# A change to a kernel

A Trainium2 kernel in raw Bass. Each change is traced through the code before it is run; then its result is given, and at the end why.

## The kernel

This version passes the check below. Parts that the changes do not touch are left out, as marked.

~~~python
from contextlib import ExitStack
import concourse.bass as bass
from concourse import mybir
F32 = mybir.dt.float32
F32R = mybir.dt.float32r
ALU = mybir.AluOpType
ACT = mybir.ActivationFunctionType
AX = mybir.AxisListType
P = 128
BANK = 512
BLOCK_TILES = [2, 3, 3]
NB = len(BLOCK_TILES)
FIRST_TILE = [sum(BLOCK_TILES[:b]) for b in range(NB)]
FFN_ORDER = [1, 0, 2]
# ... lines 15 to 20 stand in the diff
            soft1=14, soft2=15, soft3=16, turn_r=18, copy_r=19)
def attention_experts(nc, x, ctx, g_xattn, g_ffn, wq, bq, wk, bk, wv, bv, w1, b1, w2, b2, wr, br, out):
    _, NTOK, D = x.shape
    _, NKEY, C = ctx.shape
    HID = wq.shape[1]
    E, _, H = w1.shape
    NT = NTOK // P
    FULL = NKEY // P
    TAIL = NKEY - FULL * P
    NC = FULL + 1
    CA = C + 1
    NG = -(-NC // TRANSPOSE_GROUP)
    UNITS = -(-NC // 2)
    HC = H // P
    FU = E * HC
    SCALE = float(HID) ** -0.5
    MAXN = max(BLOCK_TILES) * P
    assert D == P and HID == P and sum(BLOCK_TILES) == NT and TAIL > 0 and C == 96
    xv = x.rearrange("a (p t) d -> p (a t) d", t=NT)
    outv = out.rearrange("a (p t) d -> p (a t) d", t=NT)
    ctxv = ctx[0, 0:FULL * P, :].rearrange("(p j) c -> p j c", j=FULL)
    def group_chunks(g):
# ... lines 43 to 60 stand in the diff
        def sem(name):
            return stack.enter_context(nc.semaphore(name))
        raw = sb("raw", [P, NC, C])
        ctx_hi = sb("ctx_hi", [P, NC * CA], F32R)
        ctx_lo = sb("ctx_lo", [P, NC * C], F32R)
        ctxT_hi = sb("ctxT_hi", [P, NC * P], F32R)
        ctxT_lo = sb("ctxT_lo", [P, NC * P], F32R)
        ch = ctx_hi[:, :].rearrange("p (j c) -> p j c", c=CA)
        cl = ctx_lo[:, :].rearrange("p (j c) -> p j c", c=C)
        w1_hi = ctxT_hi[:, 0:E * H]
        w1_lo = ctxT_lo[:, 0:E * H]
        w2_hi = ctx_hi[:, 0:E * H].rearrange("p (e c d) -> p e c d", e=E, d=D)
        w2_lo = ctx_lo[:, 0:E * H].rearrange("p (e c d) -> p e c d", e=E, d=D)
        w_raw = sb("w_raw", [P, W_RING, 2, H])
        ident = sb("ident", [P, P])
        wq_sb = sb("wq_sb", [P, HID])
# ... lines 77 to 85 stand in the diff
        tanh_g = sb("tanh_g", [P, 2])
        minus_half = sb("minus_half", [P, NT])
        earlier = sb("earlier", [P, E, E])
# ... lines 89 to 93 left out
        veps = sb("veps", [P, 2, NT])
        rstd = sb("rstd", [P, 2, NT])
# ... lines 96 to 98 left out
        q_hi = sb("q_hi", [CA, NTOK], F32R)
        q_lo = sb("q_lo", [C, NTOK], F32R)
        pmax = sb("pmax", [P, NT, NMAX])
        nmax = sb("nmax", [P, NT])
# ... lines 103 to 108 stand in the diff
        xT_hi = sb("xT_hi", [P, NTOK], F32R)
        xT_lo = sb("xT_lo", [P, NTOK], F32R)
        lg = sb("lg", [P, NT, E])
# ... lines 112 to 126 left out
        r_b = sb("r_b", [P, 2, MAXN])
# ... lines 128 to 131 left out
        ps = stack.enter_context(nc.psum_tensor("ps", [P, 8, BANK], F32))
        SPAIR = [ps[:, 0:2, :], ps[:, 2:4, :]]
        MPAIR = ps[:, 4:6, :]
        UB = [ps[:, 6, :], ps[:, 7, :]]
        small_in, x_in, w_consts_in = sem("small_in"), sem("x_in"), sem("w_consts_in")
        ctx_in = [sem(f"ctx_in{g}") for g in range(NG)]
# ... lines 138 to 148 stand in the diff
        u_copied, projected, resid_ready, logits_ready, soft_in, exp_ready = sem("u_copied"), sem("projected"), sem("resid_ready"), sem("logits_ready"), sem("soft_in"), sem("exp_ready")
        xT_lo_ready, routed_ready, r_turned, r_copied = sem("xT_lo_ready"), sem("routed_ready"), sem("r_turned"), sem("r_copied")
        w_hi_ready, w_lo_ready = sem("w_hi_ready"), sem("w_lo_ready")
        h_made, h_ready, h_lo_ready, h_used = sem("h_made"), sem("h_ready"), sem("h_lo_ready"), sem("h_used")
        r_spread, r_b_ready, y_scaled, y_added = sem("r_spread"), sem("r_b_ready"), sem("y_scaled"), sem("y_added")
        y_turned, result_ready = sem("y_turned"), sem("result_ready")
        dve_step = sem("dve_step")
        def width(b):
            return BLOCK_TILES[b] * P
        def tiles(b):
# ... lines 159 to 179 stand in the diff
            sync.dma_start(tok[:, :, :], xv).then_inc(x_in, 16)
            for g in range(NG):
                js = group_chunks(g)
                whole = min(js[-1] + 1, FULL)
# ... lines 184 to 189 stand in the diff
                slot, landed = w_raw[:, e % W_RING, :, :], w_in[e % W_RING]
                sync.dma_start(slot[:, 0, :], w1[e]).then_inc(landed, 16)
                sync.dma_start(slot[:, 1, :].rearrange("p (c d) -> p c d", d=D),
                               w2[e].rearrange("(c p) d -> p c d", p=P)).then_inc(landed, 16)
            for k, b in enumerate(FFN_ORDER):
                sync.wait_ge(result_ready, k + 1)
                sync.dma_start(outv[:, tiles(b), :], result[:, tiles(b), :]).then_inc(out_done, 16)
            sync.wait_ge(out_done, 16 * NB)
        @block.gpsimd
        def _(pool):
            steps = [0]
            def step(ins):
                steps[0] += 1
                ins.then_inc(pool_step, 1)
                pool.wait_ge(pool_step, steps[0])
            step(nc.gpsimd.memset(ident[:, :], 0.0))
# ... lines 206 to 220 stand in the diff
                                    base=0, pattern=[[1, E], [-1, E]], channel_multiplier=0)
            for half in range(2):
                step(nc.gpsimd.affine_select(out=sel_f, in_=sel_f, compare_op=ALU.not_equal,
# ... lines 224 to 243 stand in the diff
                b = FFN_ORDER[k]
                if e:
                    pool.wait_ge(y_scaled, k * E + e + 1)
                    if e > 1:
                        pool.wait_ge(y_added, k * (E - 1) + e - 1)
                    nc.gpsimd.tensor_tensor(acc[:, span(b)], acc[:, span(b)], y_r[:, e % 2, 0:width(b)],
                                            ALU.add).then_inc(y_added, 1)
            for e in range(E):
                pool.wait_ge(w_hi_ready, e + 1)
                nc.gpsimd.tensor_tensor(w1_lo[:, e * H:(e + 1) * H], w_raw[:, e % W_RING, 0, :],
                                        w1_hi[:, e * H:(e + 1) * H].bitcast(F32), ALU.subtract)
                nc.gpsimd.tensor_tensor(w2_lo[:, e, :, :].rearrange("p c d -> p (c d)"),
# ... lines 256 to 293 stand in the diff
                nc.scalar.copy(xT[:, span(b)], UB[0][:, 0:width(b)]).then_inc(x_copied, 1)
# ... lines 295 to 320 stand in the diff
                    act.wait_ge(ex_used, (b + 1) * UNITS)
                    nc.scalar.copy(u_sb[:, 0:n], UB[b % 2][0:CA, 0:n]).then_inc(u_copied, 1)
                if i == POST["turn"]:
                    act.wait_ge(x_turned, NB + b + 1)
                    nc.scalar.copy(xT[:, span(b)], UB[b % 2][:, 0:n])
                    nc.scalar.copy(xT_hi[:, span(b)], UB[b % 2][:, 0:n]).then_inc(x_copied, 1)
                if i == POST["soft2"]:
                    act.wait_ge(soft_in, b + 1)
                    nc.scalar.activation(le[:, tiles(b), :], ld[:, tiles(b), :], ACT.Exp).then_inc(exp_ready, 1)
                if i == POST["copy_r"]:
                    act.wait_ge(r_turned, b + 1)
                    nc.scalar.copy(rT[:, span(b)], UB[b % 2][0:2 * E, 0:n]).then_inc(r_copied, 1)
            for b in range(NB):
                n = width(b)
                for i in range(UNITS):
# ... lines 336 to 341 stand in the diff
                    scores = SPAIR[u % 2][:, 0:len(js), 0:n]
                    nc.scalar.activation(ex_pair(ex, u % P_RING, js, n), scores, ACT.Exp)
                    nc.scalar.activation(ex_pair(ex_hi, u % P_RING, js, n), scores, ACT.Exp).then_inc(ex_ready, 1)
                    if b:
                        post(b - 1, i)
            for k, b in enumerate(FFN_ORDER):
# ... lines 348 to 362 stand in the diff
                    nc.scalar.activation(hid(ex, u, n), src, ACT.Relu, bias=cols[:, i:i + 1])
                    nc.scalar.activation(hid(ex_hi, u, n), src, ACT.Relu, bias=cols[:, i:i + 1]).then_inc(h_ready, 1)
                    if k == 0:
                        post(NB - 1, i)
        @block.vector
        def _(dve):
            steps = [0]
            def step(ins):
                steps[0] += 1
                ins.then_inc(dve_step, 1)
                dve.wait_ge(dve_step, steps[0])
            def statistics(which, b):
                for t in range(BLOCK_TILES[b]):
                    last = nc.vector.bn_stats(stats[:, which, FIRST_TILE[b] + t, :], tok[:, FIRST_TILE[b] + t, :])
                step(last)
                for t in range(BLOCK_TILES[b]):
                    last = nc.vector.bn_aggr(mv[:, which, FIRST_TILE[b] + t, :], stats[:, which, FIRST_TILE[b] + t, :])
                step(last)
                nc.vector.tensor_scalar(veps[:, which, tiles(b)], mv[:, which, tiles(b), 1], EPS, None,
                                        ALU.add).then_inc(var_ready, 1)
            def normalize(which, b):
                dve.wait_ge(rstd_ready, which * NB + b + 1)
                for t in range(FIRST_TILE[b], FIRST_TILE[b] + BLOCK_TILES[b]):
# ... lines 386 to 414 stand in the diff
                                        negate=True).then_inc(nmax_ready, 1)
            def row_max(b):
# ... lines 417 to 448 stand in the diff
                bank = UB[b % 2]
                if i == POST["residual"]:
                    dve.wait_ge(projected, b + 1)
                    proj = bank[:, 0:nt * (HID + 1)].rearrange("p (t h) -> p t h", h=HID + 1)
                    step(nc.vector.reciprocal(rsum[:, ts], proj[:, :, HID]))
                    dve.wait_ge(tanh_ready, 1)
                    step(nc.vector.tensor_scalar(gsum[:, ts], rsum[:, ts], tanh_g[:, 0:1], None, ALU.mult))
                    for t in range(nt):
                        ft = FIRST_TILE[b] + t
# ... lines 458 to 462 left out
                if i == POST["normalize"]:
                    normalize(1, b)
                if i == POST["split"]:
                    dve.wait_ge(x_copied, NB + b + 1)
                    nc.vector.tensor_tensor(xT_lo[:, span(b)], xT[:, span(b)], xT_hi[:, span(b)].bitcast(F32),
# ... lines 468 to 474 stand in the diff
                    nc.vector.tensor_tensor(ld[:, ts, :], lg[:, ts, :],
                                            lmax[:, ts].unsqueeze(2).to_broadcast([P, nt, E]),
                                            ALU.subtract).then_inc(soft_in, 1)
                    own = lg[:, ts, :].unsqueeze(3).to_broadcast([P, nt, E, E])
# ... lines 479 to 487 left out
                if i == POST["soft3"]:
# ... lines 489 to 496 left out
                    step(nc.vector.reciprocal(pinv[:, ts], psumw[:, ts]))
                    step(nc.vector.tensor_tensor(routed[:, ts, :], picked[:, ts, :],
                                                 pinv[:, ts].unsqueeze(2).to_broadcast([P, nt, E]), ALU.mult))
                    step(nc.vector.tensor_copy(r_hi[:, ts, :], routed[:, ts, :]))
# ... lines 501 to 532 stand in the diff
                dve.wait_ge(h_used, k * FU + (e + 1) * HC)
                dve.wait_ge(r_b_ready, k * E + e + 1)
                if e > 2 or (k and e > 0):
# ... lines 536 to 539 left out
                nc.vector.scalar_tensor_tensor(out=dst, in0=MPAIR[:, e % 2, 0:n],
                                               scalar=cols[:, E * HC + e:E * HC + e + 1],
                                               in1=r_b[:, e % 2, 0:n], op0=ALU.add, op1=ALU.mult).then_inc(y_scaled, 1)
            def finish_block(k):
                b = FFN_ORDER[k]
                dve.wait_ge(y_turned, k + 1)
                nt = BLOCK_TILES[b]
# ... lines 547 to 569 stand in the diff
                    if k == 0:
                        post(NB - 1, i)
            scale_output(NB - 1, E - 1)
            finish_block(NB - 1)
# ... lines 574 to 590 stand in the diff
                for t in range(BLOCK_TILES[b]):
                    last = nc.tensor.transpose(bank[:, t * P:(t + 1) * P], norm[:, FIRST_TILE[b] + t, :], ident[:, :])
# ... lines 593 to 599 stand in the diff
                pe.wait_ge(q_copied, b + 1)
# ... lines 601 to 620 stand in the diff
                    ft = FIRST_TILE[b] + t
                    last = nc.tensor.matmul(MPAIR[C:CA, 0, t * P:(t + 1) * P], nmax[:, ft:ft + 1], ident[:, :],
                                            start=True, stop=True)
                last.then_inc(max_row, 1)
            def q_chain(b):
                if b > 0:
                    pe.wait_ge(qk_copied, b)
# ... lines 628 to 653 stand in the diff
                n = width(b)
# ... lines 655 to 662 stand in the diff
                    dst = SPAIR[u % 2][:, k, 0:n]
                    keys = slice(j * P, (j + 1) * P)
                    nc.tensor.matmul(dst, ctxT_hi[0:CA, keys], q_hi[:, span(b)], start=True, stop=False)
                    nc.tensor.matmul(dst, ctxT_hi[0:C, keys], q_lo[:, span(b)], start=False, stop=False)
                    last = nc.tensor.matmul(dst, ctxT_lo[0:C, keys], q_hi[0:C, span(b)], start=False, stop=True)
                last.then_inc(scores_ready, 1)
            def values(b, i):
                u = b * UNITS + i
                n = width(b)
                js = unit_chunks(i)
                dst = UB[b % 2]
                pe.wait_ge(lo_ready, u + 1)
                if b == 0:
                    g = js[-1] // TRANSPOSE_GROUP
# ... lines 677 to 682 stand in the diff
                    nc.tensor.matmul(dst[0:CA, 0:n], ch[:, j, :], hi, start=(j == 0), stop=False)
                    nc.tensor.matmul(dst[0:C, 0:n], cl[:, j, :], hi, start=False, stop=False)
                    last = nc.tensor.matmul(dst[0:CA, 0:n], ch[:, j, :], lo, start=False, stop=(j == NC - 1))
                last.then_inc(ex_used, 1)
            def post(b, i):
                n, nt = width(b), BLOCK_TILES[b]
# ... lines 689 to 694 stand in the diff
                    last.then_inc(projected, 1)
                if i == POST["turn"]:
                    turn_x(1, b, bank)
                if i == POST["logits"]:
                    pe.wait_ge(x_copied, NB + b + 1)
                    for t in range(nt):
                        ft = FIRST_TILE[b] + t
                        last = nc.tensor.matmul(bank[:, t * E:(t + 1) * E], xT[:, ft * P:(ft + 1) * P], wr_sb[:, :],
                                                start=True, stop=True)
                    last.then_inc(logits_ready, 1)
                if i == POST["turn_r"]:
# ... lines 706 to 709 left out
                    last.then_inc(r_turned, 1)
# ... lines 711 to 722 left out
            def hidden(k, i):
# ... lines 724 to 726 left out
                if i % HC == 0:
# ... lines 728 to 733 left out
                    if k * E + e >= 1:
                        pe.wait_ge(r_b_ready, k * E + e)
                    nc.tensor.matmul(UB[1][:, 0:n], sel[:, e, :], rT[:, span(b)], start=True, stop=True).then_inc(r_spread, 1)
# ... lines 737 to 742 left out
                nc.tensor.matmul(dst, w1_lo[:, rows_], xT_hi[:, span(b)], start=False, stop=True).then_inc(h_made, 1)
            def expert_out(k, i):
                b, u = FFN_ORDER[k], k * FU + i
                n = width(b)
                e, c = divmod(i, HC)
                pe.wait_ge(h_lo_ready, u + 1)
                if c == 0 and k * E + e >= 2:
                    pe.wait_ge(y_scaled, k * E + e - 1)
                dst = MPAIR[:, e % 2, 0:n]
                hi, lo = hid(ex_hi, u, n), hid(ex_lo, u, n)
                nc.tensor.matmul(dst, w2_hi[:, e, c, :], hi, start=(c == 0), stop=False)
                nc.tensor.matmul(dst, w2_hi[:, e, c, :], lo, start=False, stop=False)
                nc.tensor.matmul(dst, w2_lo[:, e, c, :], hi, start=False, stop=(c == HC - 1)).then_inc(h_used, 1)
            def turn_output(k):
# ... lines 757 to 760 left out
                    pe.wait_ge(result_ready, k)
                for t in range(BLOCK_TILES[b]):
# ... lines 763 to 769 stand in the diff
                    if k == 0:
# ... lines 771 to 778 stand in the diff
        'L0_ffn_br']
_OUTS = [((1, 1024, 128), 'float32')]
# ... lines 781 to 798 left out
~~~

## The check

Each version is built for the chip and then run in the instruction-level simulator with its race detector on. The run must end, and the outputs must be finite and agree with the reference within bounds. A version can fail by a data race, a semaphore race, a deadlock, NaN or inf, wrong values, a read of memory that it has not written, or a refusal by the build. The simulator fills memory that was never written with NaN and refuses most reads of bytes that still belong to an earlier tile.

## Change 1, to the kernel above

~~~diff
--- before.py
+++ after.py
@@ -15,6 +15,8 @@
 TRANSPOSE_GROUP = 8
 LAG = 2
 P_RING = 3
+H_LAG = 3
+H_RING = 2 * P_RING
 W_RING = 2
 EPS = 1e-5
 POST = dict(u_copy=3, project=5, residual=6, normalize=8, turn=10, split=11, logits=13,
@@ -43,18 +45,19 @@
         return range(g * TRANSPOSE_GROUP, min((g + 1) * TRANSPOSE_GROUP, NC))
     def unit_chunks(i):
         return range(2 * i, min(2 * i + 2, NC))
-    def max_slots(b):
-        n, wide = BLOCK_TILES[b], NKEY // (2 * BANK)
-        last = NKEY - wide * 2 * BANK
-        assert last <= BANK
-        slots = [((t,), 2 * BANK * w, BANK, w) for w in range(wide) for t in range(n)]
-        slots += [(tuple(range(t, min(t + 2, n))), 2 * BANK * wide, last, wide) for t in range(0, n, 2)]
-        return slots
-    NMAX = NKEY // (2 * BANK) + 1
-    SLOTS = [max_slots(b) for b in range(NB)]
+    NMAX = -(-NKEY // BANK)
+    SLOTS = [[(t, w * BANK, min(BANK, NKEY - w * BANK), w) for w in range(NMAX) for t in range(n)]
+             for n in BLOCK_TILES]
     SLOTS_BEFORE = [sum(len(s) for s in SLOTS[:b]) for b in range(NB)]
-    FIRST_SLOT_UNIT = 1
     MAX_ROW_UNIT = UNITS - 2
+    def slots_at(b, i):
+        if b + 1 == NB or i >= MAX_ROW_UNIT - 2:
+            return []
+        n = len(SLOTS[b + 1])
+        return range(i * n // (MAX_ROW_UNIT - 2), (i + 1) * n // (MAX_ROW_UNIT - 2))
+    def split_unit(e):
+        last_chunk = ((e + 1) * H - 1) // C
+        return last_chunk // 2
     with ExitStack() as stack:
         def sb(name, shape, dt=F32):
             return stack.enter_context(nc.sbuf_tensor(name, shape, dt))
@@ -77,9 +80,10 @@
         wk_sb = sb("wk_sb", [CA, HID])
         wkT = sb("wkT", [HID, CA])
         wv_sb = sb("wv_sb", [CA, HID + 1])
-        NROW = E * HC + E + 1
+        NROW = E * HC + E
         rows = sb("rows", [NROW, P])
         cols = sb("cols", [P, NROW])
+        bq_sb = sb("bq_sb", [P, 1])
         wr_sb = sb("wr_sb", [P, E])
         br_sb = sb("br_sb", [P, E])
         gates = sb("gates", [P, 2])
@@ -103,6 +107,7 @@
         ex = sb("ex", [P, P_RING, 2 * MAXN])
         ex_hi = sb("ex_hi", [P, P_RING, 2 * MAXN], F32R)
         ex_lo = sb("ex_lo", [P, P_RING, 2 * MAXN], F32R)
+        ctxT_f = ex[:, :, :].rearrange("p r n -> p (r n)")
         u_sb = sb("u_sb", [CA, MAXN])
         rsum = sb("rsum", [P, NT])
         gsum = sb("gsum", [P, NT])
@@ -138,11 +143,13 @@
         w_in = [sem(f"w_in{r}") for r in range(W_RING)]
         out_done = sem("out_done")
         ident_ready, pad_zeroed, ones_ready, sel_ready, pool_step = sem("ident_ready"), sem("pad_zeroed"), sem("ones_ready"), sem("sel_ready"), sem("pool_step")
+        column_ready = sem("column_ready")
         small_turned, small_copied, tanh_ready = sem("small_turned"), sem("small_copied"), sem("tanh_ready")
+        rows_turned, rows_copied, psum_ones = sem("rows_turned"), sem("rows_copied"), sem("psum_ones")
         var_ready, rstd_ready, norm_ready = sem("var_ready"), sem("rstd_ready"), sem("norm_ready")
         x_turned, x_copied = sem("x_turned"), sem("x_copied")
         q_made, q_copied, qk_made, qk_copied, q_lo_ready = sem("q_made"), sem("q_copied"), sem("qk_made"), sem("qk_copied"), sem("q_lo_ready")
-        ctx_turned, ctxT_hi_ready, ctxT_lo_ready = sem("ctx_turned"), sem("ctxT_hi_ready"), sem("ctxT_lo_ready")
+        ctx_turned, ctxT_hi_ready, ctxT_f_ready, ctxT_lo_ready = sem("ctx_turned"), sem("ctxT_hi_ready"), sem("ctxT_f_ready"), sem("ctxT_lo_ready")
         ctx_hi_ready, ctx_lo_ready = sem("ctx_hi_ready"), sem("ctx_lo_ready")
         max_scores, max_reduced, nmax_ready, max_row, row_ready = sem("max_scores"), sem("max_reduced"), sem("nmax_ready"), sem("max_row"), sem("row_ready")
         scores_ready, ex_ready, lo_ready, ex_used = sem("scores_ready"), sem("ex_ready"), sem("lo_ready"), sem("ex_used")
@@ -159,21 +166,15 @@
             return slice(FIRST_TILE[b], FIRST_TILE[b] + BLOCK_TILES[b])
         def span(b):
             return slice(FIRST_TILE[b] * P, (FIRST_TILE[b] + BLOCK_TILES[b]) * P)
-        def max_pair(b, s):
-            return SPAIR[1] if b == 0 and s % 2 else MPAIR
-        def slots_at(b, i):
-            if b + 1 == NB:
-                return []
-            s = i - FIRST_SLOT_UNIT
-            return [s] if 0 <= s < len(SLOTS[b + 1]) else []
-        assert all(len(SLOTS[b + 1]) + FIRST_SLOT_UNIT < MAX_ROW_UNIT for b in range(NB - 1))
+        def flat(pair):
+            return pair.rearrange("p k n -> p (k n)")
         assert POST["copy_r"] < UNITS
         def bank_of_hidden(u):
             return ps[:, u % 4, :]
         def ex_pair(buf, slot, chunks, n):
             return buf[:, slot, 0:len(chunks) * n].rearrange("p (k n) -> p k n", n=n)
         def hid(buf, u, n):
-            return buf[:, u % P_RING, 0:n]
+            return buf[:, :, :].rearrange("p r n -> p (r n)")[:, (u % H_RING) * MAXN:(u % H_RING) * MAXN + n]
         block = stack.enter_context(nc.Block())
         @block.sync
         def _(sync):
@@ -184,6 +185,14 @@
                 sync.dma_start(raw[:, js[0]:whole, :], ctxv[:, js[0]:whole, :]).then_inc(ctx_in[g], 16)
             sync.wait_ge(pad_zeroed, 1)
             sync.dma_start(raw[0:TAIL, FULL, :], ctx[0, FULL * P:NKEY, :]).then_inc(ctx_in[NG - 1], 16)
+            sync.dma_start(wv_sb[0:C, 0:HID], wv).then_inc(w_consts_in, 16)
+            sync.dma_start(wv_sb[C:CA, 0:HID], bv.rearrange("(a h) -> a h", a=1)).then_inc(w_consts_in, 16)
+            sync.dma_start(wr_sb[:, :], wr).then_inc(w_consts_in, 16)
+            sync.dma_start(br_sb[:, :], br.rearrange("(a e) -> a e", a=1).partition_broadcast(P)).then_inc(w_consts_in, 16)
+            sync.dma_start(gates[:, 0:1], g_xattn.rearrange("(a e) -> a e", a=1).partition_broadcast(P)).then_inc(w_consts_in, 16)
+            sync.dma_start(gates[:, 1:2], g_ffn.rearrange("(a e) -> a e", a=1).partition_broadcast(P)).then_inc(w_consts_in, 16)
+            sync.dma_start(rows[0:E * HC, :], b1.rearrange("e (c p) -> (e c) p", p=P)).then_inc(w_consts_in, 16)
+            sync.dma_start(rows[E * HC:NROW, :], b2).then_inc(w_consts_in, 16)
             for e in range(E):
                 if e >= W_RING:
                     sync.wait_ge(w_lo_ready, e - W_RING + 1)
@@ -206,15 +215,41 @@
             nc.gpsimd.affine_select(out=ident[:, :], in_=ident[:, :], compare_op=ALU.not_equal, fill=1.0,
                                     base=0, pattern=[[-1, P]], channel_multiplier=1).then_inc(ident_ready, 1)
             nc.gpsimd.memset(raw[:, FULL, :], 0.0).then_inc(pad_zeroed, 1)
-            nc.gpsimd.memset(minus_half[:, :], -0.5)
-            step(nc.gpsimd.memset(wv_sb[:, HID:HID + 1], 0.0))
-            step(nc.gpsimd.memset(wv_sb[C:CA, HID:HID + 1], 1.0))
-            step(nc.gpsimd.memset(ctxT_hi[C:CA, 0:NKEY].bitcast(F32), 1.0))
+            step(nc.gpsimd.memset(minus_half[:, :], -0.5))
+            def inverse_deviation(k):
+                which, b = k // NB, k % NB
+                pool.wait_ge(var_ready, k + 1)
+                nc.gpsimd.tensor_tensor(rstd[:, which, tiles(b)], veps[:, which, tiles(b)],
+                                        minus_half[:, tiles(b)], ALU.pow).then_inc(rstd_ready, 1)
+            inverse_deviation(0)
+            last = (NG - 1) * TRANSPOSE_GROUP * P
+            pool.wait_ge(rstd_ready, 1)
+            step(nc.gpsimd.memset(ctxT_hi[C:CA, last:NKEY].bitcast(F32), 1.0))
             step(nc.gpsimd.memset(ctxT_hi[C:CA, NKEY:NC * P].bitcast(F32), 0.0))
             nc.gpsimd.memset(ch[:, 0:FULL, C].bitcast(F32), 1.0)
             step(nc.gpsimd.memset(ch[:, FULL, C:CA].bitcast(F32), 0.0))
             nc.gpsimd.memset(ch[0:TAIL, FULL, C:CA].bitcast(F32), 1.0).then_inc(ones_ready, 1)
             pool.wait_ge(ones_ready, 1)
+            for g in range(NG):
+                js = group_chunks(g)
+                w = len(js) * P
+                pool.wait_ge(ctxT_f_ready, g + 1)
+                nc.gpsimd.tensor_tensor(ctxT_lo[0:C, js[0] * P:js[0] * P + w],
+                                        ctxT_f[0:C, g % 2 * TRANSPOSE_GROUP * P:g % 2 * TRANSPOSE_GROUP * P + w],
+                                        ctxT_hi[0:C, js[0] * P:js[0] * P + w].bitcast(F32),
+                                        ALU.subtract).then_inc(ctxT_lo_ready, 1)
+                if g + 1 < NB:
+                    inverse_deviation(g + 1)
+            for g in range(NG):
+                js = group_chunks(g)
+                pool.wait_ge(ctx_hi_ready, g + 1)
+                nc.gpsimd.tensor_tensor(cl[:, js[0]:js[-1] + 1, :], raw[:, js[0]:js[-1] + 1, :],
+                                        ch[:, js[0]:js[-1] + 1, 0:C].bitcast(F32),
+                                        ALU.subtract).then_inc(ctx_lo_ready, 1)
+            pool.wait_ge(ctx_lo_ready, NG)
+            step(nc.gpsimd.memset(wv_sb[:, HID:HID + 1], 0.0))
+            nc.gpsimd.memset(wv_sb[C:CA, HID:HID + 1], 1.0).then_inc(column_ready, 1)
+            pool.wait_ge(column_ready, 1)
             nc.gpsimd.memset(earlier[:, :, :], 1.0)
             step(nc.gpsimd.memset(sel_f, 0.0))
             nc.gpsimd.affine_select(out=earlier[:, :, :], in_=earlier[:, :, :], compare_op=ALU.is_gt, fill=0.0,
@@ -224,20 +259,6 @@
                                              fill=1.0, base=-E * half, pattern=[[-1, E], [0, P]],
                                              channel_multiplier=1))
             nc.gpsimd.tensor_copy(sel[:, :, :], sel_f).then_inc(sel_ready, 1)
-            def inverse_deviation(k):
-                which, b = k // NB, k % NB
-                pool.wait_ge(var_ready, k + 1)
-                nc.gpsimd.tensor_tensor(rstd[:, which, tiles(b)], veps[:, which, tiles(b)],
-                                        minus_half[:, tiles(b)], ALU.pow).then_inc(rstd_ready, 1)
-            inverse_deviation(0)
-            for g in range(NG):
-                js = group_chunks(g)
-                pool.wait_ge(ctx_hi_ready, g + 1)
-                nc.gpsimd.tensor_tensor(cl[:, js[0]:js[-1] + 1, :], raw[:, js[0]:js[-1] + 1, :],
-                                        ch[:, js[0]:js[-1] + 1, 0:C].bitcast(F32),
-                                        ALU.subtract).then_inc(ctx_lo_ready, 1)
-                if g + 1 < NB:
-                    inverse_deviation(g + 1)
             for b in range(NB - 1):
                 inverse_deviation(NB + b)
             def add_output(k, e):
@@ -256,38 +277,35 @@
                                         w_raw[:, e % W_RING, 1, :],
                                         w2_hi[:, e, :, :].rearrange("p c d -> p (c d)").bitcast(F32),
                                         ALU.subtract).then_inc(w_lo_ready, 1)
-                if e == 1:
-                    inverse_deviation(2 * NB - 1)
-                if e >= 2:
-                    add_output(0, e - 2)
-            for e in range(E - 2, E):
-                add_output(0, e)
-            for k in range(1, NB):
+            inverse_deviation(2 * NB - 1)
+            for k in range(NB):
                 for e in range(E):
                     add_output(k, e)
         @block.scalar
         def _(act):
-            act.dma_start(rows[0:E * HC, :], b1.rearrange("e (c p) -> (e c) p", p=P)).then_inc(small_in, 16)
-            act.dma_start(rows[E * HC:E * HC + E, :], b2).then_inc(small_in, 16)
-            act.dma_start(rows[E * HC + E:NROW, :], bq.rearrange("(a h) -> a h", a=1)).then_inc(small_in, 16)
             act.dma_start(wk_sb[0:C, :], wk).then_inc(small_in, 16)
             act.dma_start(wk_sb[C:CA, :], bk.rearrange("(a h) -> a h", a=1)).then_inc(small_in, 16)
-            act.dma_start(wq_sb[:, :], wq).then_inc(w_consts_in, 16)
-            act.dma_start(wv_sb[0:C, 0:HID], wv).then_inc(w_consts_in, 16)
-            act.dma_start(wv_sb[C:CA, 0:HID], bv.rearrange("(a h) -> a h", a=1)).then_inc(w_consts_in, 16)
-            act.dma_start(wr_sb[:, :], wr).then_inc(w_consts_in, 16)
-            act.dma_start(br_sb[:, :], br.rearrange("(a e) -> a e", a=1).partition_broadcast(P)).then_inc(w_consts_in, 16)
-            act.dma_start(gates[:, 0:1], g_xattn.rearrange("(a e) -> a e", a=1).partition_broadcast(P)).then_inc(w_consts_in, 16)
-            act.dma_start(gates[:, 1:2], g_ffn.rearrange("(a e) -> a e", a=1).partition_broadcast(P)).then_inc(w_consts_in, 16)
+            act.dma_start(wq_sb[:, :], wq).then_inc(small_in, 16)
+            act.dma_start(bq_sb[:, :], bq.rearrange("(h a) -> h a", a=1)).then_inc(small_in, 16)
+            act.preload_act_table(ACT.Exp)
             act.wait_ge(small_turned, 1)
-            nc.scalar.copy(cols[:, :], UB[1][:, 0:NROW])
-            nc.scalar.copy(wkT[:, :], UB[1][:, 64:64 + CA]).then_inc(small_copied, 1)
+            nc.scalar.copy(wkT[:, :], UB[1][:, 0:CA]).then_inc(small_copied, 1)
+            def copy_ctxT(g):
+                js = group_chunks(g)
+                w = len(js) * P
+                rows_ = CA if g + 1 < NG else C
+                act.wait_ge(ctx_turned, g + 1)
+                if g == 0:
+                    act.wait_ge(psum_ones, 1)
+                nc.scalar.copy(ctxT_hi[0:rows_, js[0] * P:js[0] * P + w],
+                               flat(SPAIR[g % 2])[0:rows_, 0:w]).then_inc(ctxT_hi_ready, 1)
+                if g >= 2:
+                    act.wait_ge(ctxT_lo_ready, g - 1)
+                half = g % 2 * TRANSPOSE_GROUP * P
+                nc.scalar.copy(ctxT_f[0:C, half:half + w], flat(SPAIR[g % 2])[0:C, 0:w]).then_inc(ctxT_f_ready, 1)
             def copy_ctx(g):
                 js = group_chunks(g)
-                w = len(js) * P
-                act.wait_ge(ctx_turned, g + 1)
-                nc.scalar.copy(ctxT_hi[0:C, js[0] * P:js[0] * P + w],
-                               SPAIR[0].rearrange("p k n -> p (k n)")[0:C, 0:w]).then_inc(ctxT_hi_ready, 1)
+                act.wait_ge(ctx_in[g], 16 if js[-1] < FULL else 32)
                 nc.scalar.copy(ch[:, js[0]:js[-1] + 1, 0:C], raw[:, js[0]:js[-1] + 1, :]).then_inc(ctx_hi_ready, 1)
             def copy_x(b):
                 act.wait_ge(x_turned, b + 1)
@@ -295,26 +313,30 @@
             def copy_q(b):
                 act.wait_ge(q_made, b + 1)
                 nc.scalar.activation(qT[:, 0:width(b)], UB[1][:, 0:width(b)], ACT.Identity,
-                                     bias=cols[:, NROW - 1:NROW]).then_inc(q_copied, 1)
+                                     bias=bq_sb[:, :]).then_inc(q_copied, 1)
             def copy_qk(b):
                 act.wait_ge(qk_made, b + 1)
                 nc.scalar.activation(q_f[:, span(b)], UB[0][0:CA, 0:width(b)], ACT.Copy, scale=SCALE)
                 nc.scalar.activation(q_hi[:, span(b)], UB[0][0:CA, 0:width(b)], ACT.Copy,
                                      scale=SCALE).then_inc(qk_copied, 1)
-            copy_ctx(0)
+            copy_ctxT(0)
             copy_x(0)
             copy_q(0)
-            copy_ctx(1)
             copy_qk(0)
-            act.wait_ge(w_consts_in, 7 * 16)
-            nc.scalar.activation(tanh_g[:, :], gates[:, :], ACT.Tanh).then_inc(tanh_ready, 1)
+            copy_ctxT(1)
             for g in range(2, NG):
-                copy_ctx(g)
-                b = g - 3
+                copy_ctxT(g)
+                b = g - 2
                 if 1 <= b < NB:
                     copy_x(b)
                     copy_q(b)
                     copy_qk(b)
+            for g in range(NG):
+                copy_ctx(g)
+            act.wait_ge(w_consts_in, 8 * 16)
+            nc.scalar.activation(tanh_g[:, :], gates[:, :], ACT.Tanh).then_inc(tanh_ready, 1)
+            act.wait_ge(rows_turned, 1)
+            nc.scalar.copy(cols[:, :], UB[1][:, 0:NROW]).then_inc(rows_copied, 1)
             def post(b, i):
                 n = width(b)
                 if i == POST["u_copy"]:
@@ -336,6 +358,8 @@
                     u = b * UNITS + i
                     js = unit_chunks(i)
                     act.wait_ge(scores_ready, u + 1)
+                    if u == 0:
+                        act.wait_ge(ctxT_lo_ready, NG)
                     if u >= P_RING:
                         act.wait_ge(ex_used, u - P_RING + 1)
                         act.wait_ge(lo_ready, u - P_RING + 1)
@@ -348,15 +372,10 @@
                 n = width(b)
                 for i in range(FU):
                     u = k * FU + i
-                    if i % HC == 0:
-                        act.wait_ge(r_spread, k * E + i // HC + 1)
-                        if k * E + i // HC >= 2:
-                            act.wait_ge(y_scaled, k * E + i // HC - 1)
-                        nc.scalar.copy(r_b[:, (i // HC) % 2, 0:n], UB[1][:, 0:n]).then_inc(r_b_ready, 1)
                     act.wait_ge(h_made, u + 1)
-                    if u >= P_RING:
-                        act.wait_ge(h_used, u - P_RING + 1)
-                        act.wait_ge(h_lo_ready, u - P_RING + 1)
+                    if u >= H_RING:
+                        act.wait_ge(h_used, u - H_RING + 1)
+                        act.wait_ge(h_lo_ready, u - H_RING + 1)
                     else:
                         act.wait_ge(ex_used, NB * UNITS)
                     src = bank_of_hidden(u)[:, 0:n]
@@ -386,29 +405,15 @@
                     last = nc.vector.tensor_scalar(norm[:, t, :], tok[:, t, :], mv[:, which, t, 0:1],
                                                    rstd[:, which, t:t + 1], ALU.subtract, ALU.mult)
                 last.then_inc(norm_ready, 1)
-            def split_ctxT(g):
-                js = group_chunks(g)
-                w = len(js) * P
-                dve.wait_ge(ctxT_hi_ready, g + 1)
-                nc.vector.tensor_tensor(ctxT_lo[0:C, js[0] * P:js[0] * P + w],
-                                        SPAIR[0].rearrange("p k n -> p (k n)")[0:C, 0:w],
-                                        ctxT_hi[0:C, js[0] * P:js[0] * P + w].bitcast(F32),
-                                        ALU.subtract).then_inc(ctxT_lo_ready, 1)
             def split_q(b):
                 dve.wait_ge(qk_copied, b + 1)
                 nc.vector.tensor_tensor(q_lo[:, span(b)], q_f[0:C, span(b)], q_hi[0:C, span(b)].bitcast(F32),
                                         ALU.subtract).then_inc(q_lo_ready, 1)
             def reduce_max(b, s):
-                ts, _, w, place = SLOTS[b][s]
+                t, _, w, place = SLOTS[b][s]
                 dve.wait_ge(max_scores, SLOTS_BEFORE[b] + s + 1)
-                t0 = FIRST_TILE[b] + ts[0]
-                pair = max_pair(b, s)
-                if place < NMAX - 1:
-                    ins = nc.vector.tensor_reduce(pmax[:, t0, place:place + 1], pair[:, :, 0:w], AX.XY, ALU.max)
-                else:
-                    ins = nc.vector.tensor_reduce(pmax[:, t0:t0 + len(ts), place], pair[:, 0:len(ts), 0:w],
-                                                  AX.X, ALU.max)
-                ins.then_inc(max_reduced, 1)
+                nc.vector.tensor_reduce(pmax[:, FIRST_TILE[b] + t, place:place + 1], MPAIR[:, s % 2, 0:w], AX.X,
+                                        ALU.max).then_inc(max_reduced, 1)
             def finish_max(b):
                 dve.wait_ge(max_reduced, SLOTS_BEFORE[b] + len(SLOTS[b]))
                 nc.vector.tensor_reduce(nmax[:, tiles(b)], pmax[:, tiles(b), :], AX.X, ALU.max,
@@ -417,32 +422,21 @@
                 dve.wait_ge(max_row, b + 1)
                 nc.vector.tensor_tensor(q_hi[C:CA, span(b)], MPAIR[C:CA, 0, 0:width(b)], q_f[C:CA, span(b)],
                                         ALU.add).then_inc(row_ready, 1)
+            nc.vector.memset(flat(SPAIR[0])[C:CA, :], 1.0)
+            nc.vector.memset(flat(SPAIR[1])[C:CA, :], 1.0).then_inc(psum_ones, 1)
             dve.wait_ge(x_in, 16)
             statistics(0, 0)
-            split_ctxT(0)
             normalize(0, 0)
-            split_ctxT(1)
+            for b in range(1, NB):
+                statistics(0, b)
+                normalize(0, b)
             split_q(0)
-            first = SLOTS[0]
-            nb0 = BLOCK_TILES[0]
-            for g in range(1, NG):
-                if g > 1:
-                    split_ctxT(g)
-                if g < NB:
-                    statistics(0, g)
-                for s in range((g - 1) * nb0, g * nb0):
-                    reduce_max(0, s)
-                if g < NB:
-                    normalize(0, g)
-                b = g - 3
-                if 1 <= b < NB:
-                    split_q(b)
-            for s in range((NG - 1) * nb0, len(first)):
+            for s in range(len(SLOTS[0])):
                 reduce_max(0, s)
             finish_max(0)
-            for b in range(max(1, NG - 3), NB):
+            row_max(0)
+            for b in range(1, NB):
                 split_q(b)
-            row_max(0)
             def post(b, i):
                 n, ts = width(b), tiles(b)
                 nt = BLOCK_TILES[b]
@@ -468,7 +462,7 @@
                                             ALU.subtract).then_inc(xT_lo_ready, 1)
                 if i == POST["soft1"]:
                     dve.wait_ge(logits_ready, b + 1)
-                    dve.wait_ge(w_consts_in, 7 * 16)
+                    dve.wait_ge(w_consts_in, 8 * 16)
                     step(nc.vector.tensor_tensor(lg[:, ts, :], bank[:, 0:nt * E].rearrange("p (t e) -> p t e", e=E),
                                                  br_sb[:, :].unsqueeze(1).to_broadcast([P, nt, E]), ALU.add))
                     step(nc.vector.tensor_reduce(lmax[:, ts], lg[:, ts, :], AX.X, ALU.max))
@@ -501,32 +495,40 @@
                     nc.vector.tensor_copy(r_cat[:, ts, 0:E], r_hi[:, ts, :].bitcast(F32))
                     nc.vector.tensor_tensor(r_cat[:, ts, E:2 * E], routed[:, ts, :], r_hi[:, ts, :].bitcast(F32),
                                             ALU.subtract).then_inc(routed_ready, 1)
+            def round_weights(e):
+                dve.wait_ge(ex_used, (NB - 1) * UNITS + split_unit(e) + 1)
+                dve.wait_ge(w_in[e % W_RING], 32 * (e // W_RING + 1))
+                nc.vector.tensor_copy(w1_hi[:, e * H:(e + 1) * H], w_raw[:, e % W_RING, 0, :])
+                nc.vector.tensor_copy(w2_hi[:, e, :, :].rearrange("p c d -> p (c d)"),
+                                      w_raw[:, e % W_RING, 1, :]).then_inc(w_hi_ready, 1)
             for b in range(NB):
                 n = width(b)
                 for i in range(UNITS):
                     u = b * UNITS + i
                     js = unit_chunks(i)
+                    for s in slots_at(b, i):
+                        reduce_max(b + 1, s)
                     dve.wait_ge(ex_ready, u + 1)
                     if u >= P_RING:
                         dve.wait_ge(ex_used, u - P_RING + 1)
                     m = len(js) * n
                     nc.vector.tensor_tensor(ex_lo[:, u % P_RING, 0:m], ex[:, u % P_RING, 0:m],
                                             ex_hi[:, u % P_RING, 0:m].bitcast(F32), ALU.subtract).then_inc(lo_ready, 1)
-                    for s in slots_at(b, i):
-                        reduce_max(b + 1, s)
+                    for e in range(E):
+                        if b == NB - 1 and i == min(split_unit(e) + LAG + 2, UNITS - 1):
+                            round_weights(e)
                     if b + 1 < NB and i == MAX_ROW_UNIT - 1:
                         finish_max(b + 1)
                     if b + 1 < NB and i == MAX_ROW_UNIT:
                         row_max(b + 1)
                     if b:
                         post(b - 1, i)
-            def round_weights(e):
-                if e == 0:
-                    dve.wait_ge(ex_used, NB * UNITS)
-                dve.wait_ge(w_in[e % W_RING], 32 * (e // W_RING + 1))
-                nc.vector.tensor_copy(w1_hi[:, e * H:(e + 1) * H], w_raw[:, e % W_RING, 0, :])
-                nc.vector.tensor_copy(w2_hi[:, e, :, :].rearrange("p c d -> p (c d)"),
-                                      w_raw[:, e % W_RING, 1, :]).then_inc(w_hi_ready, 1)
+            def spread_row(k, e):
+                dve.wait_ge(r_spread, k * E + e + 1)
+                if k * E + e >= 2:
+                    dve.wait_ge(y_scaled, k * E + e - 1)
+                nc.vector.tensor_copy(r_b[:, e % 2, 0:width(FFN_ORDER[k])],
+                                      UB[1][:, 0:width(FFN_ORDER[k])]).then_inc(r_b_ready, 1)
             def scale_output(k, e):
                 b = FFN_ORDER[k]
                 n = width(b)
@@ -547,23 +549,21 @@
                 src = UB[0][:, 0:nt * P].rearrange("p (t d) -> p t d", d=P)
                 nc.vector.scalar_tensor_tensor(out=result[:, tiles(b), :], in0=src, scalar=tanh_g[:, 1:2],
                                                in1=tok[:, tiles(b), :], op0=ALU.mult, op1=ALU.add).then_inc(result_ready, 1)
-            round_weights(0)
-            round_weights(1)
             for k, b in enumerate(FFN_ORDER):
                 n = width(b)
                 for i in range(FU):
                     u = k * FU + i
                     e = i // HC
-                    if k == 0 and i % HC == 0 and 2 <= e + 1 < E:
-                        round_weights(e + 1)
+                    if i % HC == 0:
+                        spread_row(k, e)
                     dve.wait_ge(h_ready, u + 1)
-                    if u >= P_RING:
-                        dve.wait_ge(h_used, u - P_RING + 1)
+                    if u >= H_RING:
+                        dve.wait_ge(h_used, u - H_RING + 1)
                     nc.vector.tensor_tensor(hid(ex_lo, u, n), hid(ex, u, n), hid(ex_hi, u, n).bitcast(F32),
                                             ALU.subtract).then_inc(h_lo_ready, 1)
-                    if i % HC == LAG and e > 0:
+                    if i % HC == H_LAG and e > 0:
                         scale_output(k, e - 1)
-                    if i == LAG and k > 0:
+                    if i == H_LAG and k > 0:
                         scale_output(k - 1, E - 1)
                     if i == 2 * HC and k > 0:
                         finish_block(k - 1)
@@ -574,17 +574,15 @@
         @block.tensor
         def _(pe):
             pe.wait_ge(ident_ready, 1)
-            pe.wait_ge(small_in, 5 * 16)
-            nc.tensor.transpose(UB[1][:, 0:NROW], rows[:, :], ident[0:NROW, 0:NROW])
-            nc.tensor.transpose(UB[1][:, 64:64 + CA], wk_sb[:, :], ident[0:CA, 0:CA]).then_inc(small_turned, 1)
+            pe.wait_ge(small_in, 4 * 16)
+            nc.tensor.transpose(UB[1][:, 0:CA], wk_sb[:, :], ident[0:CA, 0:CA]).then_inc(small_turned, 1)
             def turn_ctx(g):
                 js = group_chunks(g)
                 pe.wait_ge(ctx_in[g], 16 if js[-1] < FULL else 32)
-                if g:
-                    pe.wait_ge(ctxT_lo_ready, g)
-                flat = SPAIR[0].rearrange("p k n -> p (k n)")
+                if g >= 2:
+                    pe.wait_ge(ctxT_f_ready, g - 1)
                 for k, j in enumerate(js):
-                    last = nc.tensor.transpose(flat[0:C, k * P:(k + 1) * P], raw[:, j, :], ident[:, :])
+                    last = nc.tensor.transpose(flat(SPAIR[g % 2])[0:C, k * P:(k + 1) * P], raw[:, j, :], ident[:, :])
                 last.then_inc(ctx_turned, 1)
             def turn_x(which, b, bank):
                 pe.wait_ge(norm_ready, which * NB + b + 1)
@@ -593,7 +591,6 @@
                 last.then_inc(x_turned, 1)
             def make_q(b):
                 pe.wait_ge(small_copied, 1)
-                pe.wait_ge(w_consts_in, 7 * 16)
                 pe.wait_ge(x_copied, b + 1)
                 nc.tensor.matmul(UB[1][:, 0:width(b)], wq_sb[:, :], xT[:, span(b)], start=True, stop=True).then_inc(q_made, 1)
             def make_qk(b):
@@ -601,20 +598,14 @@
                 nc.tensor.matmul(UB[0][0:CA, 0:width(b)], wkT[:, :], qT[:, 0:width(b)], start=True,
                                  stop=True).then_inc(qk_made, 1)
             def score_for_max(b, s):
-                ts, key0, w, place = SLOTS[b][s]
-                pair = max_pair(b, s)
-                if b == 0:
-                    if s >= 2:
-                        pe.wait_ge(max_reduced, s - 1)
-                else:
+                t, key, w, place = SLOTS[b][s]
+                ft = FIRST_TILE[b] + t
+                if s >= 2:
+                    pe.wait_ge(max_reduced, SLOTS_BEFORE[b] + s - 1)
+                elif b:
                     pe.wait_ge(row_ready, b)
-                    pe.wait_ge(max_reduced, SLOTS_BEFORE[b] + s)
-                for k in range(2 if place < NMAX - 1 else len(ts)):
-                    t = FIRST_TILE[b] + (ts[0] if place < NMAX - 1 else ts[k])
-                    key = key0 + (k * BANK if place < NMAX - 1 else 0)
-                    last = nc.tensor.matmul(pair[:, k, 0:w], q_hi[:, t * P:(t + 1) * P], ctxT_hi[0:CA, key:key + w],
-                                            start=True, stop=True)
-                last.then_inc(max_scores, 1)
+                nc.tensor.matmul(MPAIR[:, s % 2, 0:w], q_hi[:, ft * P:(ft + 1) * P], ctxT_hi[0:CA, key:key + w],
+                                 start=True, stop=True).then_inc(max_scores, 1)
             def turn_max(b):
                 pe.wait_ge(nmax_ready, b + 1)
                 for t in range(BLOCK_TILES[b]):
@@ -628,26 +619,25 @@
                 turn_x(0, b, UB[0])
                 make_q(b)
                 make_qk(b)
-            nb0 = BLOCK_TILES[0]
             turn_ctx(0)
-            turn_x(0, 0, UB[0])
-            make_q(0)
             turn_ctx(1)
-            make_qk(0)
+            q_chain(0)
             pe.wait_ge(qk_copied, 1)
-            for g in range(1, NG):
+            per_group = TRANSPOSE_GROUP * P // BANK * BLOCK_TILES[0]
+            for g in range(NG):
                 if g > 1:
                     turn_ctx(g)
-                if g == 1:
-                    pe.wait_ge(ones_ready, 1)
-                for s in range((g - 1) * nb0, g * nb0):
-                    score_for_max(0, s)
-                b = g - 3
+                b = g - 2
                 if 1 <= b < NB:
                     q_chain(b)
-            pe.wait_ge(ctxT_hi_ready, NG)
-            for s in range((NG - 1) * nb0, len(SLOTS[0])):
-                score_for_max(0, s)
+                pe.wait_ge(ctxT_hi_ready, g + 1)
+                if g == NG - 1:
+                    pe.wait_ge(ones_ready, 1)
+                for s in range(g * per_group, min((g + 1) * per_group, len(SLOTS[0]))):
+                    score_for_max(0, s)
+            pe.wait_ge(w_consts_in, 8 * 16)
+            pe.wait_ge(qk_copied, NB)
+            nc.tensor.transpose(UB[1][:, 0:NROW], rows[:, :], ident[0:NROW, 0:NROW]).then_inc(rows_turned, 1)
             turn_max(0)
             def scores(b, i):
                 u = b * UNITS + i
@@ -655,8 +645,10 @@
                 if i == 0:
                     pe.wait_ge(row_ready, b + 1)
                     pe.wait_ge(q_lo_ready, b + 1)
-                if u == 0:
-                    pe.wait_ge(ctxT_lo_ready, NG)
+                if b == 0:
+                    pe.wait_ge(ctxT_lo_ready, unit_chunks(i)[-1] // TRANSPOSE_GROUP + 1)
+                if u < 2:
+                    pe.wait_ge(ctxT_f_ready, NG)
                 if u >= 2:
                     pe.wait_ge(ex_ready, u - 1)
                 for k, j in enumerate(unit_chunks(i)):
@@ -677,6 +669,8 @@
                     pe.wait_ge(ctx_lo_ready, g + 1)
                 if i == 0 and b >= 2:
                     pe.wait_ge(r_copied, b - 1)
+                if i == 0 and b == 1:
+                    pe.wait_ge(rows_copied, 1)
                 for k, j in enumerate(js):
                     hi = ex_hi[:, u % P_RING, k * n:(k + 1) * n]
                     lo = ex_lo[:, u % P_RING, k * n:(k + 1) * n]
@@ -689,6 +683,7 @@
                 bank = UB[b % 2]
                 if i == POST["project"]:
                     pe.wait_ge(u_copied, b + 1)
+                    pe.wait_ge(column_ready, 1)
                     for t in range(nt):
                         last = nc.tensor.matmul(bank[:, t * (HID + 1):(t + 1) * (HID + 1)], u_sb[:, t * P:(t + 1) * P],
                                                 wv_sb[:, :], start=True, stop=True)
@@ -763,7 +758,7 @@
                     ft = FIRST_TILE[b] + t
                     last = nc.tensor.transpose(UB[0][:, t * P:(t + 1) * P], acc[:, ft * P:(ft + 1) * P], ident[:, :])
                 last.then_inc(y_turned, 1)
-            for v in range(NB * FU + LAG):
+            for v in range(NB * FU + H_LAG):
                 k, i = divmod(v, FU)
                 if k < NB:
                     hidden(k, i)
@@ -771,8 +766,8 @@
                         post(NB - 1, i)
                     if k > 0 and i == 2 * HC - 1:
                         turn_output(k - 1)
-                if v >= LAG:
-                    expert_out(*divmod(v - LAG, FU))
+                if v >= H_LAG:
+                    expert_out(*divmod(v - H_LAG, FU))
             turn_output(NB - 1)
 _INS = ['x', 'ctx_768', 'g_xattn', 'g_ffn', 'L0_xattn_Wq', 'L0_xattn_bq', 'L0_xattn_Wk', 'L0_xattn_bk',
         'L0_xattn_Wv', 'L0_xattn_bv', 'L0_ffn_W1', 'L0_ffn_b1', 'L0_ffn_W2', 'L0_ffn_b2', 'L0_ffn_Wr',
~~~

### Trace

1. Hunks in order.
- Constants: `H_LAG = 3`, `H_RING = 6`.
- Max slots: one tile by 512 keys each, `NMAX = ceil(NKEY/512)`. `slots_at` can give several per unit; `split_unit(e)` is new.
- Buffers: `bq_sb` is new, `NROW` loses one row, and `ctxT_f` aliases `ex`.
- Semaphores: `column_ready`, `rows_turned`, `rows_copied`, `psum_ones`, `ctxT_f_ready`.
- Helpers: `max_pair` is removed, `flat` is added, `hid` has six slots.
- Sync: eight constant DMAs on `w_consts_in`.
- Pool: `inverse_deviation(0)` moves first, pool makes `ctxT_lo`, and the column, `earlier` and `sel` work comes later. All weight splits precede `add_output`.
- Scalar: `small_in` has four DMAs. A table preload is added, `ctxT` gets two copies, `copy_ctx` moves later, `cols` is copied late, and `r_b` copies go away.
- Vector: ones are written into PSUM row 96, the prologue is reordered, `round_weights` moves into block 2, and `spread_row` is new.
- Tensor: `turn_ctx` alternates `SPAIR`, the rows transpose is late, and the waits change.

2. Sizes. `MAXN` is 384, so `ex` holds 3*768 = 2304 columns. `ctxT_f` needs 2*1024 = 2048 and `hid` needs 6*384 = 2304; both fit. `bq_sb` and `pmax` add only small per-partition storage.

3. Row 96 of `ctxT_hi`. Does every key column get its one? DVE fills both pairs at `[C:CA]`, then `psum_ones`. ACT waits on it at g = 0 and copies 97 rows for every group but the last. The transposes write partitions 0 to 95, exactly three quadrants, so they leave row 96 alone. The last group's row comes from the pool memsets, ones up to NKEY and zeros beyond. PE waits `ones_ready` at `g == NG - 1`, before the last slots.

4. Do the memset and the first transposes collide in a bank? Nothing orders them, but the quadrants differ (3 against 0 to 2). The Trainium skill's PSUM page states that accesses to different quadrants of one bank may coincide and measured them clean. Not a conflict.

5. `SPAIR` reuse. `turn_ctx(2)` waits `ctxT_f_ready` 1, which follows both ACT reads of group 0. Scores with `u < 2` wait `ctxT_f_ready` NG, so both pairs are drained before they are overwritten.

6. `ctxT_f` reuse. ACT at g = 2 waits `ctxT_lo_ready` 1, the pool's read of group 0's half; g = 3 waits 2. The first exponential into `ex` waits `ctxT_lo_ready` NG. Pool operands are all SBUF, so legal.

7. Prologue cycle? Pool does deviation 0 after `var_ready` 1. DVE normalizes block 0, and PE, having issued `turn_ctx(0)` and `turn_ctx(1)`, runs `q_chain(0)`. ACT does ctxT 0, x, q, qk, ctxT 1. Pool then handles group 0 and deviation 1, group 1 and deviation 2. DVE's three normalizations need no max scores, so it reaches `reduce_max(0, 0)`. At g = 3 PE turns group 3, then `q_chain(1)`; ACT has `copy_ctxT(3)` then `copy_x(1)`, the same order. g = 4 gives block 2. The queues advance.

8. Max slots, block 0: `per_group` is 2*2 = 4, and slots 4g to 4g+3 cover keys 1024g to 1024g+1023, whose copy is awaited by `ctxT_hi_ready >= g + 1`. Slot s uses bank `s % 2` and waits `max_reduced` s-1, the count after slot s-2. In later blocks slot 0 waits `row_ready` b, after every earlier reduction and the read of the max row. Every `place` is written. `slots_at` ends at `MAX_ROW_UNIT - 3`, before `finish_max`.

9. DVE now reduces slots before `ex_ready`. PE's scores(u) need only `ex_ready` u-1, which needs no current-unit reduction. The PE loop placing the slots is left out; no cycle shows in the printed waits.

10. Constants. PE waits `small_in` 64 = four DMAs (wk, bk, wq, bq); ACT reads `bq_sb` after `small_turned`, so it is ordered. `w_consts_in` has eight DMAs and every wait is for 128. `wv_sb`'s extra column is guarded by `column_ready`. The rows transpose into `UB[1]` follows `qk_copied` NB. Block 1's first value matmul waits `rows_copied`. DVE's later read of `cols` follows that chain through `h_used`.

11. `earlier` was formerly made before deviation 0. Is it still ordered? `normalize(1, b)` waits `rstd_ready` 4 or more, and pool issues those after building `earlier` and `sel`. DVE's softmax stages come after. `sel_f`'s storage is in left-out lines, so its later write cannot be judged.

12. Weights over context. For e, columns reach (e+1)H-1. Strides are 128, 97 and 96, and dividing by 96 gives the highest chunk, so waiting for that unit's `ex_used` covers all four buffers. H is not printed. `POST["copy_r"] = 19` must occur within FU, and the old `NROW` fitted below 64; H = 512 with E = 8 fits. Then e = 0 runs at unit 2+4 = 6, e = 1 at 5+4 = 9, e = 2 at 7+4 = 11, e = 7 at min(25, UNITS-1).

13. Can `round_weights(2)` hang? It needs `w_in[0]` 64, hence `w_lo_ready` 1, hence pool past deviation 4, hence DVE's `statistics(1, 1)` in post(1) near unit 6. Unit 11 is later, so it is satisfied. For a capped unit, `lo_ready` of that unit is issued first, so PE can finish the values.

14. FFN ring. With u < 6 ACT waits `ex_used` NB*UNITS; u = 6 waits `h_used` 1 and `h_lo_ready` 1. PE's `expert_out(0)` comes at v = 3, so no cycle.

15. `H_LAG` and HC. `i % HC == 3` needs HC of at least 4. HC = 4 holds for H = 512; the old code already needed 3. For e = 1, i = 7 scales expert 0, which needs `h_used` 4; PE issues `expert_out(3)` at v = 6. `expert_out` for e = 2, c = 0 at v = 11 needs `y_scaled` 1, available.

16. `spread_row`. At (k, e) it waits `y_scaled` kE+e-1, the scale of e-2, done at i = (e-1)*4+3. Across blocks, scale(k-1, E-1) at i = 3 precedes `spread_row(k, 1)` at i = 4. PE overwrites `UB[1]` only after `r_b_ready`. Post(2) uses `UB[0]`.

17. Pool postpones `add_output` until all splits and deviation 5. All `w_hi_ready` increments come within block 2, and `var_ready` 6 comes near i = 6 of k = 0. The first `y_added` need at e = 3 is i = 19, so no cycle.

18. `act.preload_act_table(ACT.Exp)` is the one unfamiliar builder call; the Trainium skill does not say whether it exists. Tanh shares the exp set there, so values are unaffected.

19. Weighing: no certain fault was found. The riskiest new access is the early weight write over live context, closed by `dve.wait_ge(ex_used, (NB - 1) * UNITS + split_unit(e) + 1)`. Residual doubts are the unseen `sel_f` storage, HC and the preload call. The forecast is a pass.

Verdict before the run: it passes the check (chance of passing: 77 in 100).

### Result

The version passed the check.

## Why change 1 passed

A near version failed with a data race:

~~~text
RaceCondition: Single-core race (core 0)
WRITE(r_b) without proper synchronization with prior op READ(r_b) which is DVE instruction #323, but this WRITE is only synchronized with DVE instructions through #320.
Prior Instruction I-1909 : DVE TensorScalarPtr wait:S[r_b_ready]>=1 out=[dt.float32@acc_set+256:[[1024, 128], [1, 384]]] in=[dt.float32@ps_set+2048:[[4096, 128], [1, 384]], dt.float32@cols_set+32:[[40, 128], [1, 1]], dt.float32@r_b_set:[[768, 128], [1, 384]]] op0=AluOpType.add reverse0=False op1=AluOpType.mult reverse1=False apply_transpose=False is_tensor_scalar_addr=False is_scalar_tensor_tensor=True is_tensor_tensor_scan=False negate_second_output=False  update:S[y_scaled]++1
[cut]
~~~

From that version to this one:

~~~diff
--- before.py
+++ after.py
@@ -526,4 +526,6 @@
             def spread_row(k, e):
                 dve.wait_ge(r_spread, k * E + e + 1)
+                if k * E + e >= 2:
+                    dve.wait_ge(y_scaled, k * E + e - 1)
                 nc.vector.tensor_copy(r_b[:, e % 2, 0:width(FFN_ORDER[k])],
                                       UB[1][:, 0:width(FFN_ORDER[k])]).then_inc(r_b_ready, 1)
~~~

The easiest place to break is the two-slot buffer `r_b`, whose copy moved from the scalar queue to the vector queue. `scale_output` reads `r_b[:, e % 2, 0:n]`, and `spread_row` two experts later overwrites that slot. The passing code waits `dve.wait_ge(y_scaled, k * E + e - 1)`. At k = 0, e = 2 this means `y_scaled` 1, which only the read for expert 0 supplies.

The near version lacks exactly that wait. Its message names DVE #323 as the prior reader: `r_b_set` at offset 0, `ps_set+2048` (bank 4, `MPAIR[:, 0]`), `cols_set+32`, `acc_set+256` (block 1). That is `scale_output(0, 0)`. The write was synchronized only through #320. The writer's id is not printed; it is likely `spread_row(0, 2)`, the first reuse of slot 0.

The rule comes from the message: in this checker, queue order on DVE does not order the write after the read; a wait or an explicit drain must. The old scalar copy carried the same condition, `act.wait_ge(y_scaled, k * E + i // HC - 1)`, and the move kept it. The wait adds no cycle: the scaling runs at i = 7, the copy at i = 8.

On a chip. No chip run of this version is shown, and a pass in the simulator leaves that open.

The trace in hindsight. The forecast was right. Step 16 decided the tested risk: it matched `y_scaled` kE+e-1 to the scale of e-2 and placed that at i = (e-1)*4+3. Step 19 nevertheless ranked the early weight write as riskiest. Step 9 is false in "need only `ex_ready` u-1": `scores` also waits `row_ready` and `q_lo_ready` at i = 0, `ctxT_lo_ready` in block 0 and `ctxT_f_ready` for u < 2. Step 12's guess of E = 8, H = 512 is borne out: `cols` has 40 columns and its expert-0 column is 32, so HC = 4. Steps 9, 11 and 13 leaned on left-out lines (slot placement, `sel_f`, the block statistics). The pass settles for the checker the doubts about `sel_f` and `preload_act_table`.

To carry over. When a copy into a two-slot buffer moves onto the same engine as the slot's reader, check that it still waits on the semaphore of the read two uses earlier; this checker does not accept queue order in its place.
